# A change to a kernel

A Trainium2 kernel in raw Bass. Each change is traced through the code before it is run; then its result is given, and at the end why.

## The inputs

The reference program's inputs, by name, type and shape:

~~~text
x: float32 [6250, 128]
src: int32 [106250]
dst: int32 [106250]
edge_type_4: int32 [106250]
edge_weight: float32 [106250]
L0_gnn_W: float32 [128, 128]
L0_gnn_b: float32 [128]
L1_gnn_W1: float32 [4, 256, 128]
L1_gnn_b1: float32 [4, 128]
L1_gnn_W2: float32 [4, 128, 128]
L1_gnn_b2: float32 [4, 128]
L1_gnn_W_ih: float32 [384, 128]
L1_gnn_W_hh: float32 [384, 128]
L1_gnn_b_ih: float32 [384]
L1_gnn_b_hh: float32 [384]
~~~

## The kernel

This version passes the check below. Parts that the changes do not touch are left out, as marked.

~~~python
from contextlib import ExitStack
import numpy as np
import concourse.bass as bass
from concourse import mybir
from concourse.alu_op_type import AluOpType as ALU
F32 = mybir.dt.float32
BF16 = mybir.dt.bfloat16
I32 = mybir.dt.int32
ACT = mybir.ActivationFunctionType
AX = mybir.AxisListType.X
P = 128
WIN = 32
GT = 4
PR = 2
GP = GT // PR
NG = 4
UT = GT * NG
CW = 125
LAG = 4
FAR = 1.0e6
EPS = 1e-5
def gnn_program(nc, x, src, dst, etype, eweight, W0, b0, W1, b1, W2, b2, Wih, Whh, bih, bhh, out,
                force_general=False):
    N, D = x.shape
    E = src.shape[0]
    T = W1.shape[0]
    KEYS = WIN * T
    NCH = N // CW
    NTILE = -(-E // P)
    NB = -(-NTILE // UT)
    NT = NB * UT
    NBLK = 4
    PB = NT // PR // NBLK
    NCOL = NT + UT
    NW = -(-N // WIN)
# ... lines 36 to 41 stand in the diff
    p_tab = nc.dram_tensor("p_tab", [N, T * D], F32).ap()
    q_tab = nc.dram_tensor("q_tab", [NPAD, T * D], F32).ap()
    h_tab = nc.dram_tensor("h_tab", [NCH * P, CW], F32).ap()
    c_tab = nc.dram_tensor("c_tab", [NCH * T, CW], F32).ap()
    base_tab = nc.dram_tensor("base_tab", [NT // PR], I32).ap()
    p_rows = p_tab.rearrange("n (t d) -> (n t) d", t=T)
    q_rows = q_tab.rearrange("n (t d) -> (n t) d", t=T)
    with ExitStack() as ctx:
        def sb(name, shape, dt=F32):
            return ctx.enter_context(nc.sbuf_tensor(name, shape, dt))
        def sem(name):
            return ctx.enter_context(nc.semaphore(name))
        xs = sb("xs", [P, NCH, D])
        accs = sb("accs", [P, NPAD * T])
        acc0 = accs[:, 0:NPAD]
        cnt = accs[0:T, NPAD:2 * NPAD]
        A0 = 2 * NPAD
        def tmp(n, dt=F32):
# ... lines 60 to 68 stand in the diff
        w_t = sb("w_t", [P, NCOL])
        src_t = sb("src_t", [P, NCOL], I32)
        src4_t = sb("src4_t", [P, NCOL], I32)
        base_row = sb("base_row", [1, NT // PR], I32)
        base_f = sb("base_f", [PB, NBLK])
# ... lines 74 to 80 stand in the diff
        ones = sb("ones", [P, P])
        iota = sb("iota", [P, KEYS])
        w0t = sb("w0t", [P, D])
        w1a = sb("w1a", [P, T, D])
        w1b = sb("w1b", [P, T, D])
        w2 = sb("w2", [P, T, D])
        b2s = sb("b2s", [T, D])
        wih = sb("wih", [P, 3, D])
        whh = sb("whh", [P, 3, D])
        brow = sb("brow", [1, (1 + T) * D])
        b0r = sb("b0r", [P, D])
        b1r = sb("b1r", [P, T * D])
        bg_raw = sb("bg_raw", [6, D])
        bg = sb("bg", [P, 6])
        brz = sb("brz", [P, 2])
        G = sb("G", [P, NG, GT, D])
        rowno = sb("rowno", [P, 2, UT], I32)
        hot = sb("hot", [P, NG, GT, KEYS])
        hotT = sb("hotT", [P, 2, GT * P])
        rows = sb("rows", [P, 2, GT, D])
        qwin = sb("qwin", [P, NG, GP, D])
# ... lines 102 to 117 stand in the diff
        stf = st[:, :, :].rearrange("p a b -> p (a b)")
        gru = stf[:, 0:5 * CW].rearrange("p (a b) -> p a b", a=5)
# ... lines 120 to 129 stand in the diff
        class Steps:
            def __init__(self, key, names, ahead=1):
                self.sem, self.names, self.m, self.ahead = s[key], names.split(), len(names.split()), ahead
            def start(self, eng):
                eng.sem_inc(self.sem, self.ahead * self.m)
            def at(self, name, c, back=0):
                return c * self.m + ((self.ahead - back) * self.m + self.names.index(name) + 1)
            def wait(self, eng, name, c, back=0):
# ... lines 138 to 152 stand in the diff
        n_pair_last = E // (PR * P) - (NBLK - 1) * PB
        n_tail = E % (PR * P)
        assert 0 < n_tail and n_pair_last == PB - 1
        def bcast(ap, n):
# ... lines 157 to 180 stand in the diff
            eng.wait_ge(s["baseout"], 16)
            eng.dma_start(base_row[:, :], base_tab.rearrange("(a n) -> a n", a=1)).then_inc(s["basein"], 16)
            eng.wait_ge(s["qpad"], 1)
            half = (NPAD - N) // 2
            eng.dma_start(q_tab[N:N + half, :], zrows[0:half, :]).then_inc(s["mid_st"], 16)
            eng.dma_start(q_tab[N + half:NPAD, :], zrows[0:NPAD - N - half, :]).then_inc(s["upd_st"], 16)
        def act_prologue(eng):
            eng.wait_ge(s["const"], 5)
            def ld(to, ap):
                eng.dma_start(to, ap).then_inc(s["wload"], 16)
            ld(w_raw[:, 0, :], W0)
            ld(w_raw[:, 1:4, :], Wih.rearrange("(k p) d -> p k d", k=3))
            ld(w_raw[:, 4:7, :], Whh.rearrange("(k p) d -> p k d", k=3))
            ld(brow[:, 0:D], b0.rearrange("(a d) -> a d", a=1))
            ld(brow[:, D:], b1.rearrange("(a t) d -> a (t d)", a=1))
            ld(bg_raw[0:3, :], bih.rearrange("(k d) -> k d", k=3))
            ld(bg_raw[3:6, :], bhh.rearrange("(k d) -> k d", k=3))
            ld(w1a[:, :, :], W1[:, 0:D, :].rearrange("t f g -> f t g"))
# ... lines 199 to 204 stand in the diff
            eng.activation(whh[:, :, :].rearrange("p k d -> p (k d)"), pb[1][:, 0:3 * D], ACT.Copy)
            eng.activation(bg[:, :], pb[1][:, 384:390], ACT.Copy)
            eng.activation(b1r[:, :], pb[3][:, :], ACT.Copy)
            eng.activation(b0r[:, :], pb[2][:, 0:D], ACT.Copy).then_inc(s["sets"], 1)
        def act_edges(eng):
            for n, to in enumerate((src_t, rel_t, typ_t, w_t, src4_t, key_t)):
                eng.wait_ge(s["preT"], n + 1)
                b = 4 + 2 * (n % 2)
                half = NT // 2
                for k in range(2):
                    ins = eng.activation(
                        to[:, k * half:(k + 1) * half].rearrange("e (g p r) -> e g r p", g=NBLK // 2, r=PR),
                        pb[b + k][:, 0:half].rearrange("e (g r p) -> e g r p", g=NBLK // 2, r=PR), ACT.Copy)
                ins.then_inc(s["preC"], 1)
            eng.wait_ge(s["preC"], 6)
            eng.activation(src_t[:, NT:], src_t[:, 0:UT], ACT.Copy)
# ... lines 221 to 227 stand in the diff
                eng.transpose(pb[1][:, k * D:(k + 1) * D], w_raw[:, 4 + k, :], ident[:, :])
            eng.transpose(pb[1][:, 384:390], bg_raw[:, :], ident[0:6, 0:6])
# ... lines 230 to 239 stand in the diff
                b = 4 + 2 * (n % 2)
                for k in range(NBLK * PR):
                    c = k * PB % (NT // 2)
                    ins = eng.transpose(pb[b + 2 * k // (NBLK * PR)][:, c:c + PB],
                                        a[:, k // PR, k % PR * P:(k % PR + 1) * P], ident[0:PB, 0:PB])
                ins.then_inc(s["preT"], 1)
        def pool_prologue(eng):
            L = NBLK - 1
            eng.memset(dst_i[:, L, :], int(FAR)).then_inc(s["pads"], 1)
            eng.memset(src_i[:, L, :], 0).then_inc(s["pads"], 1)
            eng.memset(typ_i[:, L, :], 0).then_inc(s["pads"], 1)
            eng.memset(w_a[:, L, :], 0.0).then_inc(s["pads"], 1)
            eng.memset(ones[:, :], 1.0).then_inc(s["const"], 1)
            eng.wait_ge(s["const"], 1)
            eng.affine_select(out=ident[:, :], in_=ones[:, :], compare_op=ALU.is_equal, fill=0.0, base=0,
                              pattern=[[-1, P]], channel_multiplier=1).then_inc(s["const"], 1)
            eng.iota(iota[:, :], [[1, KEYS]], base=0, channel_multiplier=0,
                     allow_small_or_imprecise_dtypes=True).then_inc(s["const"], 1)
            eng.iota(tile_no[:, :], [[PR * PB, NBLK]], base=0, channel_multiplier=PR,
                     allow_small_or_imprecise_dtypes=True).then_inc(s["const"], 1)
# ... lines 260 to 418 stand in the diff
                    step(j, n, q, w, NG - q if last else NG)
                    if c is not None:
                        chunk(c, j * (UT // PR), q)
            def alone(c, pairs):
                for k in range(NG):
                    chunk(c, pairs, k)
            if general:
                with eng.Fori(0, NW) as w:
                    if sweep_start:
                        sweep_start(w * NB, w)
                    with eng.Fori(0, NB - 1) as j:
                        body(j, w * NB + j, w)
                    body(NB - 1, w * NB + (NB - 1), w, last=True)
                    if sweep_end:
                        sweep_end(w)
                with eng.Fori(0, NCH) as c:
# ... lines 435 to 445 left out
        class Group:
            def __init__(self, j, n, q, ahead=0):
# ... lines 448 to 452 left out
                turn = 1 if q + ahead < NG else 2
# ... lines 454 to 457 left out
        def pairs_in(eng, key, g, back=0, p=0):
            eng.wait_ge(s[key], g.pair + (RING * GP - back * GP + p))
        def bases(eng, j, w, first=0, many=UT // PR):
            if w is not None:
                return [w * WIN] * many
            _, v = nc.values_load_multi_w_load_instructions(
                base_row[0:1, bass.ds(j * (UT // PR) + first, many)], engines=[eng.engine], min_val=0, max_val=LASTB,
                skip_runtime_bounds_check_because="they were clamped to this range")
            return v
        def first_rownos(eng, layer_no, table, ev):
            eng.tensor_copy(rowno[:, layer_no, :], table[:, 0:UT]).then_inc(s[ev], NG)
        def next_rownos(eng, layer_no, table, ev, g):
            eng.tensor_copy(rowno[:, layer_no, g.slot * GT:(g.slot + 1) * GT],
                            table[:, bass.ds(g.col + UT, GT)]).then_inc(s[ev], 1)
        def sums_in(eng, key, pairs):
            eng.wait_ge(s[key], pairs + RING * GP)
        def l0_pool(eng, general):
            def sweep_end(w):
                eng.wait_ge(s["out0"], (w + 1) * (NB * NG) + RING)
                apart(eng)
                for k in s_g0:
                    eng.dma_reset(range(k.num, k.num + 1))
# ... lines 480 to 486 stand in the diff
                apart(eng)
                for t in range(GT):
                    k = g.slot * GT + t
                    eng.indirect_dma_start(G[:, g.slot, t, :], None, t0_tab,
                                           bass.IndirectOffsetOnAxis(rowno[:, 0, k:k + 1], 0)).then_inc(s_g0[g.slot], 16)
            layer(eng, general, step, lambda c, pairs, k: None, sweep_end=sweep_end)
        def l0_dve(eng, general):
            eng.sem_inc(s["hot0"], RING)
            eng.sem_inc(s["acc0"], RING * GP)
# ... lines 496 to 504 stand in the diff
                eng.tensor_tensor(typehot[:, g.slot], mid(iota[:, 0:T], GT), bcast(typ_t[:, cols], T), ALU.is_equal)
                eng.tensor_tensor(nodehot[:, g.slot], mid(iota[:, 0:WIN], GT), bcast(rel_t[:, cols], WIN),
                                  ALU.is_equal).then_inc(s["dv0"], 1)
                eng.wait_ge(s["dv0"], g.gi + 1)
                eng.tensor_tensor(nodew[:, g.slot], nodehot[:, g.slot], bcast(w_t[:, cols], WIN),
                                  ALU.mult).then_inc(s["hot0"], 1)
            AHEAD = 2
            base = {}
            def step(j, n, q, w, left):
# ... lines 514 to 518 left out
                eng.wait_ge(*grp("out0", g))
                next_rownos(eng, 0, src_t, "idx0", g)
                o = pb[g.two]
                for p in range(GP):
# ... lines 523 to 525 left out
                    eng.tensor_tensor(a, o[:, p * WIN:(p + 1) * WIN], a, ALU.add)
                    a = cnt[:, bass.ds(b, WIN)]
                    eng.tensor_tensor(a, o[0:T, 256 + p * WIN:256 + (p + 1) * WIN], a, ALU.add).then_inc(s["acc0"], 1)
# ... lines 529 to 531 left out
            def sweep_end(w):
                eng.wait_ge(s["hot0"], (w + 1) * (NB * NG) + RING)
                eng.tensor_scalar(rel_t[:, :], rel_t[:, :], float(-WIN), None, ALU.add).then_inc(s["shift"], 1)
                eng.wait_ge(s["shift"], w + 1)
            def chunk(c, pairs, k):
                xc = xs[0:CW, bass.ds(c, 1), :].rearrange("p a d -> p (a d)")
                if k == 0:
                    MP.wait(eng, "sumsT", c)
                    MA.wait(eng, "x1", c, 1)
                    MD.done(eng.tensor_tensor(x1s, pb[6][0:CW, 0:D], xc, ALU.add))
# ... lines 542 to 548 stand in the diff
            layer(eng, general, step, chunk, sweep_start, sweep_end)
            MA.wait(eng, "cnt", NCH - 1)
            MD.wait(eng, "q", NCH - 1)
            eng.memset(accs[:, 0:A0], 0.0).then_inc(s["zeroed"], 1)
        def l0_act(eng, general):
            MA.start(eng)
            def chunk(c, pairs, k):
                cols = bass.ds(c * CW, CW)
                if k == 0:
                    sums_in(eng, "acc0", pairs)
                    eng.wait_ge(s["mid_st"], c * 64 + 16)
                    MP.wait(eng, "sumsT", c, 1)
                    MA.done(eng.activation(st[:, 0, 0:CW], acc0[:, cols], ACT.Copy))
                    MA.done(eng.activation(g_cnt[:, :], cnt[:, cols], ACT.Copy))
# ... lines 563 to 569 stand in the diff
                if k == 2:
                    MP.wait(eng, "pq", c)
                    MA.done(eng.activation(st[0:CW, 1, :], pb[7][0:CW, :], ACT.Copy))
            layer(eng, general, lambda *a: None, chunk)
        def l0_pe(eng, general):
            eng.sem_inc(s["out0"], RING)
            MP.start(eng)
            eng.wait_ge(s["t0_done"], 2 * NH + 2)
            def step(j, n, q, w, left):
                g = Group(j, n, q)
                eng.wait_ge(*grp("hot0", g))
                eng.wait_ge(s_g0[g.slot], g.gathered)
                pairs_in(eng, "acc0", g, back=1)
                o = pb[g.two]
# ... lines 584 to 587 left out
                for t in range(GT):
                    p = t // PR
                    ins = eng.matmul(o[0:T, 256 + p * WIN:256 + (p + 1) * WIN], typehot[:, g.slot, t, :],
                                     nodehot[:, g.slot, t, :], start=t % PR == 0, stop=t % PR == PR - 1)
                ins.then_inc(s["out0"], 1)
            def sweep_end(w):
                eng.wait_ge(s["swept0"], w + 1)
            def chunk(c, pairs, k):
                if k == 0:
                    MA.wait(eng, "sums", c)
                    MD.wait(eng, "x1", c, 1)
                    MP.done(eng.transpose(pb[6][0:CW, 0:D], st[:, 0, 0:CW], ident[:, :]))
                if k == 1:
                    MD.wait(eng, "h", c)
                    MA.wait(eng, "hT", c, 1)
                    MP.done(eng.transpose(pb[6][:, 256:256 + CW], st[0:CW, 0, P:2 * P], ident[0:CW, 0:CW]))
                if k == 2:
                    MA.wait(eng, "hT", c)
                    MA.wait(eng, "p", c, 1)
                    MD.wait(eng, "q", c, 1)
# ... lines 608 to 611 left out
        def l0_sp(eng, general):
            def store(to, ap):
                eng.dma_start(to, ap).then_inc(s["mid_st"], 16)
            def chunk(c, pairs, k):
                if k == 0:
                    MA.wait(eng, "cnt", c)
                    store(c_tab[bass.ds(c * T, T), :], g_cnt[:, :])
                if k == 1:
                    MA.wait(eng, "hT", c)
                    store(h_tab[bass.ds(c * P, P), :], h1s[:, :])
                if k == 2:
                    MA.wait(eng, "p", c)
                    store(p_tab[bass.ds(c * CW, CW), :], st[0:CW, 1, :])
                    MD.wait(eng, "q", c)
# ... lines 626 to 628 left out
        def l1_pool(eng, general):
            def sweep_end(w):
                eng.wait_ge(s["out1"], (w + 1) * (NB * NG) + RING)
# ... lines 632 to 635 left out
                eng.sem_inc(s["swept1"], 1)
            eng.wait_ge(s["mid_st"], MID_STORED)
            R = (NW if general else 1) * NB * NG
            eng.wait_ge(s["out0"], R + RING)
            def step(j, n, q, w, left):
                g = Group(j, n, q)
                eng.wait_ge(s["idx1"], g.gi + 1)
                eng.wait_ge(*grp("sum1", g, NG))
                apart(eng)
                for t in range(GT):
                    k = g.slot * GT + t
                    eng.indirect_dma_start(G[:, g.slot, t, :], None, p_rows,
                                           bass.IndirectOffsetOnAxis(rowno[:, 1, k:k + 1], 0)).then_inc(s_g1[g.slot], 16)
            layer(eng, general, step, lambda c, pairs, k: None, sweep_end=sweep_end)
        def l1_sp(eng, general):
            eng.wait_ge(s["mid_st"], MID_STORED)
            eng.wait_ge(s["upd_st"], 16)
            def chunk(c, pairs, k):
                if k == 0:
                    UD.wait(eng, "diff", c, 1)
                    eng.dma_start(h1s[:, :], h_tab[bass.ds(c * P, P), :]).then_inc(s["upd_ld"], 16)
                    eng.dma_start(g_cnt[:, :], c_tab[bass.ds(c * T, T), :]).then_inc(s["upd_ld"], 16)
                if k == NG - 1:
                    UD.wait(eng, "out", c)
                    eng.dma_start(out[bass.ds(c * CW, CW), :], o_st[0:CW, :]).then_inc(s["upd_st"], 16)
# ... lines 661 to 664 left out
            def windows(g, first):
                eng.wait_ge(*grp("exp1", g, NG))
                for p in range(GP):
                    b = base["v"][(g.slot - first) * GP + p]
                    eng.dma_start(qwin[:, g.slot, p, :], q_rows[bass.ds(b * T, KEYS), :]).then_inc(s_q[g.slot], 16)
            def step(j, n, q, w, left):
# ... lines 671 to 681 left out
            eng.wait_ge(s["upd_st"], 16 * NCH + 16)
        def l1_dve(eng, general):
            eng.sem_inc(s["hot1"], RING)
            eng.sem_inc(s["sum1"], RING)
            eng.sem_inc(s["acc1"], RING * GP)
            UD.start(eng)
            first_rownos(eng, 1, src4_t, "idx1")
            eng.wait_ge(s["zeroed"], 2)
            def hots(g):
                eng.wait_ge(*grp("out1", g, NG))
                eng.tensor_tensor(hot[:, g.slot], mid(iota[:, :], GT), bcast(key_t[:, bass.ds(g.col, GT)], KEYS),
                                  ALU.is_equal).then_inc(s["hot1"], 1)
            def total(g):
                eng.wait_ge(*grp("exp1", g))
                eng.wait_ge(s_g1[g.slot], g.gathered)
                eng.wait_ge(*grp("out1", g, 2))
                eng.tensor_tensor(rows[:, g.two], pb[2 + g.two][:, :].rearrange("p (t d) -> p t d", d=D), G[:, g.slot],
                                  ALU.add).then_inc(s["sum1"], 1)
                next_rownos(eng, 1, src4_t, "idx1", g)
            base = {}
            def step(j, n, q, w, left):
# ... lines 703 to 709 left out
                eng.wait_ge(*grp("out1", g))
                for p in range(GP):
                    pairs_in(eng, "acc1", g, p=p)
                    a = accs[:, bass.ds(base["v"][q * GP + p] * T, KEYS)]
                    eng.tensor_tensor(a, pb[4 + g.two][:, p * KEYS:(p + 1) * KEYS], a, ALU.add).then_inc(s["acc1"], 1)
# ... lines 715 to 718 left out
            def sweep_end(w):
                eng.wait_ge(s["hot1"], (w + 1) * (NB * NG) + RING)
                eng.tensor_scalar(key_t[:, :], key_t[:, :], float(-KEYS), None, ALU.add).then_inc(s["shift"], 1)
                eng.wait_ge(s["shift"], w + (1 + NW))
                eng.wait_ge(s["swept1"], w + 1)
# ... lines 724 to 742 left out
        def l1_act(eng, general):
            eng.sem_inc(s["tc1"], RING)
            eng.sem_inc(s["relu1"], RING)
            UA.start(eng)
            eng.activation(tiny[:, 1:2], tiny[:, 0:1], ACT.Sigmoid)
            def hot_copy(g):
                eng.wait_ge(*grp("tr1", g))
                eng.wait_ge(*grp("exp1", g, 2))
                eng.activation(hotT[:, g.two, :], pb[g.two][:, :], ACT.Copy).then_inc(s["tc1"], 1)
            def relu(g):
                eng.wait_ge(*grp("sum1", g))
                eng.activation(rows[:, g.two], rows[:, g.two], ACT.Relu).then_inc(s["relu1"], 1)
            def step(j, n, q, w, left):
# ... lines 756 to 778 left out
        def l1_pe(eng, general):
            for k in ("tr1", "exp1", "out1"):
                eng.sem_inc(s[k], RING)
# ... lines 782 to 784 left out
            MD.wait(eng, "q", NCH - 1)
            MA.wait(eng, "p", NCH - 1)
            def turn(g):
                eng.wait_ge(*grp("hot1", g))
                eng.wait_ge(*grp("tc1", g, 2))
                for t in range(GT):
                    ins = eng.transpose(pb[g.two][:, t * P:(t + 1) * P], hot[:, g.slot, t, :], ident[:, :])
                ins.then_inc(s["tr1"], 1)
            def expand(g):
                eng.wait_ge(*grp("tc1", g))
                eng.wait_ge(s_q[g.slot], g.loaded)
                eng.wait_ge(*grp("sum1", g, 2))
                for t in range(GT):
                    ins = eng.matmul(pb[2 + g.two][:, t * D:(t + 1) * D], hotT[:, g.two, t * P:(t + 1) * P],
                                     qwin[:, g.slot, t // PR, :], start=True, stop=True)
                ins.then_inc(s["exp1"], 1)
            def sums(g):
                eng.wait_ge(*grp("relu1", g))
                pairs_in(eng, "acc1", g, back=1)
                for t in range(GT):
                    p = t // PR
                    ins = eng.matmul(pb[4 + g.two][:, p * KEYS:(p + 1) * KEYS], rows[:, g.two, t, :], hot[:, g.slot, t, :],
                                     start=t % PR == 0, stop=t % PR == PR - 1)
                ins.then_inc(s["out1"], 1)
            def step(j, n, q, w, left):
# ... lines 810 to 843 left out
        def choose(eng, programs):
            eng.wait_ge(s["prep"], 1)
            flag = nc.values_load(flag_i[0:1, 0:1], engines=[eng.engine], min_val=0, max_val=1)
# ... lines 847 to 859 left out
        def _(eng):
            act_prologue(eng)
            act_edges(eng)
            first_act(eng)
            choose(eng, [l0_act, l1_act])
        @block.tensor
        def _(eng):
            pe_prologue(eng)
            pe_edges(eng)
            first_pe(eng)
# ... lines 870 to 876 stand in the diff
        @block.gpsimd
        def _(eng):
            pool_prologue(eng)
            pool_edges(eng)
            choose(eng, [l0_pool, l1_pool])
_INS = ["x", "src", "dst", "edge_type_4", "edge_weight", "L0_gnn_W", "L0_gnn_b", "L1_gnn_W1", "L1_gnn_b1", "L1_gnn_W2",
        "L1_gnn_b2", "L1_gnn_W_ih", "L1_gnn_W_hh", "L1_gnn_b_ih", "L1_gnn_b_hh"]
# ... lines 884 to 896 left out
~~~

## The check

Each version is built for the chip and then run in the instruction-level simulator with its race detector on. The run must end, and the outputs must be finite and agree with the reference within bounds. A version can fail by a data race, a semaphore race, a deadlock, NaN or inf, wrong values, a read of memory that it has not written, or a refusal by the build. The simulator fills memory that was never written with NaN and refuses most reads of bytes that still belong to an earlier tile.

## Change 1, to the kernel above

~~~diff
--- before.py
+++ after.py
@@ -36,6 +36,7 @@
     NPAD = NW * WIN
     LASTB = NPAD - WIN
     PCH = 5
+    NH = NCH // (2 * PCH)
     assert NBLK * PB * PR == NT and PB <= P
     assert D == P and KEYS == P and NCH * CW == N and CW <= P and NCH % (2 * PCH) == 0
     t0_tab = nc.dram_tensor("t0_tab", [N, D], F32).ap()
@@ -60,9 +61,9 @@
             t = accs[0:PB, A0 + n * ECOL:A0 + (n + 1) * ECOL]
             return (t if dt == F32 else t.bitcast(dt)).rearrange("p (g e) -> p g e", g=NBLK)
         ECOL = NBLK * PR * P
-        assert A0 + 11 * ECOL <= NPAD * T
+        assert A0 + 10 * ECOL <= NPAD * T
         dst_i, src_i, typ_i = tmp(0, I32), tmp(1, I32), tmp(2, I32)
-        w_a, dst_a, src_a, typ_a, rel_a, key_a, src4_a, bad_a = (tmp(n) for n in range(3, 11))
+        w_a, src_a, typ_a, rel_a, key_a, src4_a, cap_a = (tmp(n) for n in range(3, 10))
         rel_t = sb("rel_t", [P, NCOL])
         key_t = sb("key_t", [P, NCOL])
         typ_t = sb("typ_t", [P, NCOL])
@@ -74,7 +75,10 @@
         base_i = sb("base_i", [PB, NBLK], I32)
         tile_no = sb("tile_no", [PB, NBLK])
         late = sb("late", [PB, NBLK])
-        badp = sb("badp", [P, 4])
+        top = sb("top", [PB, NBLK])
+        low = sb("low", [PB, NBLK])
+        bad = sb("bad", [PB, 3, NBLK])
+        badp = sb("badp", [P, 2])
         tiny = sb("tiny", [P, 2])
         flag_i = sb("flag_i", [1, 1], I32)
         ident = sb("ident", [P, P])
@@ -102,16 +106,19 @@
         nodehot = sb("nodehot", [P, NG, GT, WIN], BF16)
         nodew = sb("nodew", [P, NG, GT, WIN])
         typehot = sb("typehot", [P, NG, GT, T], BF16)
-        stats = sb("stats", [P, 2 * PCH, 6])
-        mv = sb("mv", [P, 2 * PCH, 2])
-        sd = sb("sd", [P, 2 * PCH])
-        rs = sb("rs", [P, 2 * PCH])
+        stats = sb("stats", [P, 1, 6])
+        mv = sb("mv", [P, 2])
+        sd = sb("sd", [P, 1])
+        rs = sb("rs", [P, 1])
         st = sb("st", [P, 3, T * D])
         h1s = sb("h1s", [P, CW])
         x1s = st[0:CW, 0, 2 * P:3 * P]
         h0t = st[:, :, :].rearrange("p a b -> p (a b)")[:, 0:2 * PCH * P].rearrange("p (a b) -> p a b", a=2)
         w_raw = qwin[:, :, :, :].rearrange("p a b d -> p (a b) d")[:, 0:7, :]
         zrows = rows[:, 0, :, :].rearrange("p t d -> p (t d)")
+        xstats = rows[0:CW, 1, :, :].rearrange("p t d -> p (t d)")[:, 0:NCH * 6].rearrange("p (c k) -> p c k", k=6)
+        shift0, var0, sd0, rs0 = (rows[0:CW, 1, :, :].rearrange("p t d -> p (t d)")[:, (6 + i) * NCH:(7 + i) * NCH]
+                                  for i in range(4))
         h0 = hot[:, :, :, :].rearrange("p a b k -> p (a b k)")
         t0s = G[:, :, :, :].rearrange("p a b k -> p (a b k)")
         g_cnt = sb("g_cnt", [T, CW])
@@ -120,10 +127,10 @@
         o_st = stf[:, 2 * T * D:2 * T * D + D]
         pb = [ctx.enter_context(nc.psum_tensor(f"bank{i}", [P, 512], F32)) for i in range(8)]
         s = {n: sem("s_" + n) for n in (
-            "x0 x1 edges pads const wload wT rows_in sets prep scan flagsum flag preT preC baseout basein fload qpad "
-            "ln_d ln_a ln_p t0_store0 t0_store1 last_t0 zeroed "
-            "t0_done t0_free xcopy dv dv0 wrap idx0 idx1 swept0 swept1 zero hot0 out0 acc0 hot1 tr1 tc1 exp1 sum1 relu1 out1 acc1 shift "
+            "dst_in edges pads const wload wT step sets prep scan flagsum stats0 preT preC baseout basein qpad "
+            "sqrt0 norm0 tr0 copy0 mm0 t0_done t0_store0 t0_store1 zeroed dv0 wrap idx0 idx1 swept0 swept1 zero hot0 out0 acc0 hot1 tr1 tc1 exp1 sum1 relu1 out1 acc1 shift "
             "mid_d mid_a mid_p mid_st upd_d upd_a upd_p upd_ld upd_st").split()}
+        s_x = [sem(f"s_x{i}") for i in range(NH)]
         s_g0 = [sem(f"s_gather0_{q}") for q in range(NG)]
         s_g1 = [sem(f"s_gather1_{q}") for q in range(NG)]
         s_q = [sem(f"s_qwin{q}") for q in range(NG)]
@@ -138,15 +145,12 @@
                 eng.wait_ge(self.sem, self.at(name, c, back))
             def done(self, ins):
                 ins.then_inc(self.sem, 1)
-        MD = Steps("mid_d", "x1 stats mean eps inv newton half rstd two h q")
+        MD = Steps("mid_d", "x1 stats mean eps inv twice half rstd h q")
         MA = Steps("mid_a", "sums cnt x1 sqrt hT p")
         MP = Steps("mid_p", "sumsT hT pq")
         UD = Steps("upd_d", "rh pre diff zdiff new out")
         UA = Steps("upd_a", "agg r z n")
         UP = Steps("upd_p", "agg gates outT")
-        LD = Steps("ln_d", "stats mean eps inv newton half rstd two h")
-        LA = Steps("ln_a", "sqrt hT")
-        LP = Steps("ln_p", "hT t0", 2)
         RING = 4
         def apart(eng):
             eng.nop(nofuse=True)
@@ -157,24 +161,29 @@
             return ap.unsqueeze(2).to_broadcast([ap.shape[0], ap.shape[1], n])
         def mid(ap, n):
             return ap.unsqueeze(1).to_broadcast([ap.shape[0], n, ap.shape[1]])
-        def load_edges(eng, ap, to):
+        def load_edges(eng, ap, to, pads, ev):
             W = PR * P
             cut = (NBLK - 1) * PB * W
-            eng.dma_start(to[:, 0:NBLK - 1, :], ap[0:cut].rearrange("(g p e) -> p g e", p=PB, e=W)).then_inc(s["edges"], 16)
-            eng.wait_ge(s["pads"], 4)
+            eng.dma_start(to[:, 0:NBLK - 1, :], ap[0:cut].rearrange("(g p e) -> p g e", p=PB, e=W)).then_inc(s[ev], 16)
+            eng.wait_ge(s["pads"], pads)
             eng.dma_start(to[0:n_pair_last, NBLK - 1, :],
-                          ap[cut:cut + n_pair_last * W].rearrange("(p e) -> p e", e=W)).then_inc(s["edges"], 16)
+                          ap[cut:cut + n_pair_last * W].rearrange("(p e) -> p e", e=W)).then_inc(s[ev], 16)
             eng.dma_start(to[n_pair_last:PB, NBLK - 1, 0:n_tail],
-                          ap[E - n_tail:E].rearrange("(a e) -> a e", a=1)).then_inc(s["edges"], 16)
-        EDGES_IN = 4 * 3 * 16
-        WLOADS = 12 * 16
+                          ap[E - n_tail:E].rearrange("(a e) -> a e", a=1)).then_inc(s[ev], 16)
+        DST_IN = 3 * 16
+        EDGES_IN = 3 * 3 * 16
+        WLOADS = 11 * 16
         def sp_prologue(eng):
-            for ap, to in ((dst, dst_i), (src, src_i), (etype, typ_i), (eweight, w_a)):
-                load_edges(eng, ap, to)
-            half = NCH // 2
-            for i, k in enumerate(("x0", "x1")):
-                eng.dma_start(xs[0:CW, i * half:(i + 1) * half, :],
-                              x[i * half * CW:(i + 1) * half * CW, :].rearrange("(c p) d -> p c d", p=CW)).then_inc(s[k], 16)
+            def load_x(i):
+                m = 2 * PCH
+                eng.dma_start(xs[0:CW, i * m:(i + 1) * m, :],
+                              x[i * m * CW:(i + 1) * m * CW, :].rearrange("(c p) d -> p c d", p=CW)).then_inc(s_x[i], 16)
+            load_edges(eng, dst, dst_i, 1, "dst_in")
+            load_x(0)
+            for n, (ap, to) in enumerate(((src, src_i), (etype, typ_i), (eweight, w_a))):
+                load_edges(eng, ap, to, n + 2, "edges")
+            for i in range(1, NH):
+                load_x(i)
             eng.wait_ge(s["prep"], 4)
             with nc.allow_non_contiguous_dma(reason="one small transposition of the bases"):
                 eng.dma_start(base_tab.rearrange("(g p) -> p g", p=PB), base_i[:, :]).then_inc(s["baseout"], 16)
@@ -199,6 +208,7 @@
             ld(w1b[:, :, :], W1[:, D:2 * D, :].rearrange("t f g -> f t g"))
             ld(w2[:, :, :], W2.rearrange("t f g -> f t g"))
             ld(b2s[:, :], b2)
+            eng.activation(tiny[:, 1:2], tiny[:, 0:1], ACT.Sqrt)
             eng.wait_ge(s["wT"], 1)
             eng.activation(w0t[:, :], pb[0][:, 0:D], ACT.Copy)
             eng.activation(wih[:, :, :].rearrange("p k d -> p (k d)"), pb[0][:, D:4 * D], ACT.Copy)
@@ -221,7 +231,9 @@
             eng.activation(src4_t[:, NT:], src4_t[:, 0:UT], ACT.Copy).then_inc(s["wrap"], 1)
         def pe_prologue(eng):
             eng.wait_ge(s["const"], 3)
-            eng.wait_ge(s["wload"], 11 * 16)
+            eng.wait_ge(s["scan"], 1)
+            eng.matmul(pb[4][:, 0:1], ones[0:PB, :], badp[0:PB, 0:1], start=True, stop=True).then_inc(s["flagsum"], 1)
+            eng.wait_ge(s["wload"], WLOADS)
             for k in range(4):
                 eng.transpose(pb[0][:, k * D:(k + 1) * D], w_raw[:, k, :], ident[:, :])
             for k in range(3):
@@ -230,10 +242,7 @@
             eng.matmul(pb[2][:, 0:D], ones[0:1, :], brow[:, 0:D], start=True, stop=True)
             eng.matmul(pb[3][:, :], ones[0:1, :], brow[:, D:], start=True, stop=True).then_inc(s["wT"], 1)
         def pe_edges(eng):
-            eng.wait_ge(s["scan"], 1)
-            eng.wait_ge(s["sets"], 1)
-            eng.matmul(pb[3][:, 0:1], ones[0:PB, :], badp[0:PB, 3:4], start=True, stop=True).then_inc(s["flagsum"], 1)
-            eng.wait_ge(s["prep"], 5)
+            eng.wait_ge(s["prep"], 6)
             for n, a in enumerate((src_a, rel_a, typ_a, w_a, src4_a, key_a)):
                 if n >= 2:
                     eng.wait_ge(s["preC"], n - 1)
@@ -260,159 +269,165 @@
             eng.memset(tiny[:, 0:1], 1.0).then_inc(s["const"], 1)
             eng.memset(zrows, 0.0).then_inc(s["qpad"], 1)
         def pool_edges(eng):
-            eng.wait_ge(s["edges"], EDGES_IN)
-            eng.tensor_copy(typ_a, typ_i).then_inc(s["dv"], 1)
-            eng.tensor_copy(src_a, src_i).then_inc(s["dv"], 1)
-            eng.tensor_copy(dst_a, dst_i).then_inc(s["dv"], 1)
-            eng.wait_ge(s["dv"], 2)
-            eng.tensor_scalar(src4_a, src_a, float(T), None, ALU.mult).then_inc(s["dv"], 1)
-            eng.wait_ge(s["dv"], 4)
-            eng.tensor_tensor(src4_a, src4_a, typ_a, ALU.add).then_inc(s["dv"], 1)
-            eng.memset(h0, 0.0).then_inc(s["zero"], 1)
             eng.memset(accs[:, 0:A0], 0.0).then_inc(s["zero"], 1)
-        def dve_edges(eng):
+            eng.wait_ge(s["preT"], 6)
+            eng.memset(accs[:, A0:], 0.0).then_inc(s["zeroed"], 1)
+        in_order = [0]
+        def seq(eng, ins):
+            in_order[0] += 1
+            ins.then_inc(s["step"], 1)
+            eng.wait_ge(s["step"], in_order[0])
+        def dve_scan(eng):
             eng.wait_ge(s["const"], 4)
-            eng.wait_ge(s["dv"], 5)
-            p = [0]
-            def seq(ins):
-                p[0] += 1
-                ins.then_inc(s["rows_in"], 1)
-                eng.wait_ge(s["rows_in"], p[0])
-            seq(eng.tensor_scalar(base_f[:, :], dst_a[:, :, 0], float(LASTB), None, ALU.min))
-            seq(eng.tensor_tensor(rel_a, dst_a, bcast(base_f[:, :], PR * P), ALU.subtract))
-            seq(eng.tensor_scalar(bad_a, rel_a, float(WIN) - 0.5, None, ALU.is_gt))
-            seq(eng.scalar_tensor_tensor(bad_a, rel_a, FAR / 2, bad_a, ALU.is_lt, ALU.mult))
-            seq(eng.tensor_reduce(badp[0:PB, 0:1], bad_a, mybir.AxisListType.XY, ALU.max))
-            seq(eng.tensor_scalar(bad_a, rel_a, -0.5, None, ALU.is_lt))
-            seq(eng.tensor_reduce(badp[0:PB, 1:2], bad_a, mybir.AxisListType.XY, ALU.max))
-            seq(eng.tensor_scalar(late[:, :], tile_no[:, :], CW / UT, -float(CW * (LAG - 1)) + 0.25, ALU.mult, ALU.add))
-            seq(eng.tensor_scalar(late[:, :], late[:, :], float(LASTB), None, ALU.min))
-            seq(eng.tensor_tensor(late[:, :], base_f[:, :], late[:, :], ALU.is_lt))
-            seq(eng.tensor_reduce(badp[0:PB, 2:3], late[:, :], AX, ALU.max))
-            seq(eng.tensor_reduce(badp[0:PB, 3:4], badp[0:PB, 0:3], AX, ALU.max))
+            eng.wait_ge(s["dst_in"], DST_IN)
+            eng.tensor_scalar(cap_a, dst_i, float(N - 1), None, ALU.min)
+            eng.tensor_reduce(low[:, :], dst_i, AX, ALU.min)
+            eng.tensor_scalar(late[:, :], tile_no[:, :], CW / UT, -float(CW * (LAG - 1)) + 0.25, ALU.mult, ALU.add)
+            seq(eng, eng.tensor_scalar(base_f[:, :], dst_i[:, :, 0], float(LASTB), None, ALU.min))
+            eng.tensor_reduce(top[:, :], cap_a, AX, ALU.max)
+            seq(eng, eng.tensor_scalar(late[:, :], late[:, :], float(LASTB), None, ALU.min))
+            eng.tensor_tensor(bad[:, 0, :], base_f[:, :], late[:, :], ALU.is_lt)
+            eng.tensor_tensor(bad[:, 1, :], low[:, :], base_f[:, :], ALU.is_lt)
+            seq(eng, eng.tensor_tensor(top[:, :], top[:, :], base_f[:, :], ALU.subtract))
+            seq(eng, eng.tensor_scalar(bad[:, 2, :], top[:, :], float(WIN) - 0.5, None, ALU.is_gt))
             if force_general:
-                seq(eng.tensor_scalar(badp[0:PB, 3:4], badp[0:PB, 3:4], 1.0, None, ALU.add))
-            eng.sem_inc(s["scan"], 1)
+                seq(eng, eng.tensor_scalar(bad[:, 2, :], bad[:, 2, :], 1.0, None, ALU.add))
+            eng.tensor_reduce(badp[0:PB, 0:1], bad[:, :, :], mybir.AxisListType.XY, ALU.max).then_inc(s["scan"], 1)
+        def dve_flag(eng):
             eng.wait_ge(s["flagsum"], 1)
-            seq(eng.tensor_scalar(badp[:, 0:1], pb[3][:, 0:1], 0.5, None, ALU.is_gt))
+            seq(eng, eng.tensor_scalar(badp[:, 0:1], pb[4][:, 0:1], 0.5, None, ALU.is_gt))
             eng.tensor_copy(flag_i[:, :], badp[0:1, 0:1]).then_inc(s["prep"], 1)
             eng.tensor_scalar(badp[:, 1:2], badp[:, 0:1], -1.0, 1.0, ALU.mult, ALU.add).then_inc(s["prep"], 1)
             eng.wait_ge(s["prep"], 2)
             eng.tensor_scalar(base_f[:, :], base_f[:, :], badp[0:PB, 1:2], None, ALU.mult).then_inc(s["prep"], 1)
             eng.wait_ge(s["prep"], 3)
             eng.tensor_copy(base_i[:, :], base_f[:, :]).then_inc(s["prep"], 1)
-            seq(eng.tensor_tensor(rel_a, dst_a, bcast(base_f[:, :], PR * P), ALU.subtract))
+        def dve_edges(eng):
+            eng.wait_ge(s["edges"], EDGES_IN)
+            eng.tensor_copy(src_a, src_i)
+            eng.tensor_copy(typ_a, typ_i)
+            seq(eng, eng.tensor_tensor(rel_a, dst_i, bcast(base_f[:, :], PR * P), ALU.subtract))
+            eng.scalar_tensor_tensor(src4_a, src_a, float(T), typ_a, ALU.mult, ALU.add).then_inc(s["prep"], 1)
             eng.scalar_tensor_tensor(key_a, rel_a, float(T), typ_a, ALU.mult, ALU.add).then_inc(s["prep"], 1)
             eng.wait_ge(s["sets"], 1)
-            eng.tensor_tensor(brz[:, :], bg[:, 0:2], bg[:, 3:5], ALU.add).then_inc(s["sets"], 1)
-        def ln_dve(eng, S, A, c, m, o, get, put):
-            for i in range(m):
-                if i == 0:
-                    apart(eng)
-                ins = eng.bn_stats(stats[0:CW, o + i, :], get(i))
-            S.done(ins)
+            eng.tensor_tensor(brz[:, :], bg[:, 0:2], bg[:, 3:5], ALU.add)
+        def ln_dve(eng, S, A, c, src_rows, to):
+            var, sq, r = mv[0:CW, 1:2], sd[0:CW, :], rs[0:CW, :]
+            apart(eng)
+            S.done(eng.bn_stats(stats[0:CW, 0, :], src_rows))
             S.wait(eng, "stats", c)
             apart(eng)
-            for i in range(m):
-                ins = eng.bn_aggr(mv[0:CW, o + i, :], stats[0:CW, o + i, :])
-            S.done(ins)
+            S.done(eng.bn_aggr(mv[0:CW, :], stats[0:CW, 0, :]))
             S.wait(eng, "mean", c)
-            var, sq, r = mv[0:CW, o:o + m, 1], sd[0:CW, o:o + m], rs[0:CW, o:o + m]
             S.done(eng.tensor_scalar(var, var, EPS, None, ALU.add))
             A.wait(eng, "sqrt", c)
             S.done(eng.reciprocal(r, sq))
             S.wait(eng, "inv", c)
-            S.done(eng.tensor_tensor(r, r, var, ALU.mult))
-            S.wait(eng, "newton", c)
-            S.done(eng.tensor_tensor(sq, r, sq, ALU.add))
+            S.done(eng.scalar_tensor_tensor(sq, r, var, sq, ALU.mult, ALU.add))
+            S.wait(eng, "twice", c)
+            S.done(eng.reciprocal(r, sq))
             S.wait(eng, "half", c)
-            S.done(eng.reciprocal(r, sq))
+            S.done(eng.tensor_scalar(r, r, 2.0, None, ALU.mult))
             S.wait(eng, "rstd", c)
-            S.done(eng.tensor_scalar(r, r, 2.0, None, ALU.mult))
-            S.wait(eng, "two", c)
-            for i in range(m):
-                ins = eng.tensor_scalar(put(i), get(i), mv[0:CW, o + i, 0:1], rs[0:CW, o + i:o + i + 1],
-                                        ALU.subtract, ALU.mult)
-            S.done(ins)
-        def ln_act(eng, S, D_, c, m, o):
+            S.done(eng.tensor_scalar(to, src_rows, mv[0:CW, 0:1], r, ALU.subtract, ALU.mult))
+        def ln_act(eng, S, D_, c):
             D_.wait(eng, "eps", c)
-            S.done(eng.activation(sd[0:CW, o:o + m], mv[0:CW, o:o + m, 1], ACT.Sqrt))
-        NH = NCH // (2 * PCH)
+            S.done(eng.activation(sd[0:CW, :], mv[0:CW, 1:2], ACT.Sqrt))
         HALF = PCH * P
-        def halves(eng, f):
+        def nodes(ap, m=PCH):
+            return ap.rearrange("p (i n) -> p i n", n=P)[:, 0:m, 0:CW]
+        def dve_stats(eng):
+            for c in range(NCH):
+                if c % (2 * PCH) == 0:
+                    eng.wait_ge(s_x[c // (2 * PCH)], 16)
+                ins = eng.bn_stats(xstats[:, c, :], xs[0:CW, c, :])
+            seq(eng, ins)
+            mean_e, m2_e, mean_o, m2_o = (xstats[:, :, i] for i in (1, 2, 4, 5))
+            eng.tensor_tensor(shift0, mean_e, mean_o, ALU.add)
+            eng.tensor_tensor(var0, m2_e, m2_o, ALU.add)
+            seq(eng, eng.tensor_tensor(rs0, mean_e, mean_o, ALU.subtract))
+            seq(eng, eng.scalar_tensor_tensor(rs0, rs0, 0.25, rs0, ALU.mult, ALU.mult))
+            seq(eng, eng.scalar_tensor_tensor(var0, var0, 1.0 / D, rs0, ALU.mult, ALU.add))
+            eng.tensor_scalar(var0, var0, EPS, None, ALU.add).then_inc(s["stats0"], 1)
+            eng.wait_ge(s["sqrt0"], 1)
+            seq(eng, eng.reciprocal(rs0, sd0))
+            seq(eng, eng.tensor_tensor(rs0, rs0, var0, ALU.mult))
+            seq(eng, eng.tensor_tensor(sd0, rs0, sd0, ALU.add))
+            seq(eng, eng.reciprocal(rs0, sd0))
+            eng.scalar_tensor_tensor(shift0, shift0, -1.0, rs0, ALU.mult, ALU.mult).then_inc(s["stats0"], 1)
+            eng.tensor_scalar(sd0, rs0, 2.0, None, ALU.mult).then_inc(s["stats0"], 1)
+        def lagged(eng, first, second):
+            first(0, 0)
+            with eng.Fori(0, NH - 1) as j:
+                first(j, 1)
+                second(j, 0)
+                first(j + 1, 0)
+                second(j, 1)
+            first(NH - 1, 1)
+            second(NH - 1, 0)
+            second(NH - 1, 1)
+        def first_act(eng):
+            eng.wait_ge(s["stats0"], 1)
+            eng.activation(sd0, var0, ACT.Sqrt).then_inc(s["sqrt0"], 1)
+            eng.wait_ge(s["stats0"], 3)
             with eng.Fori(0, NH) as j:
-                f(j)
-        def first_dve(eng):
-            LD.start(eng)
-            eng.sem_inc(s["t0_done"], 2)
-            def body(j):
                 for a in range(2):
                     c = j * 2 + a
-                    hc = lambda i: h0[0:CW, a * HALF + i * P:a * HALF + (i + 1) * P]
-                    eng.wait_ge(s["xcopy"], c + 1)
-                    ln_dve(eng, LD, LA, c, PCH, a * PCH, hc, hc)
-                for a in range(2):
-                    c = j * 2 + a
-                    LP.wait(eng, "t0", c)
-                    eng.wait_ge(s["t0_free"], c + 1)
-                    q = t0s[:, a * HALF:(a + 1) * HALF].rearrange("p (i d) -> p i d", d=D)
-                    eng.tensor_tensor(q[:, 0:4, :], pb[4 + 2 * a][:, :].rearrange("p (i d) -> p i d", d=D),
-                                      mid(b0r[:, :], 4), ALU.add)
-                    eng.tensor_tensor(q[:, 4, :], pb[5 + 2 * a][:, 0:D], b0r[:, :], ALU.add).then_inc(s["t0_done"], 1)
-            halves(eng, body)
-        def first_act(eng):
-            LA.start(eng)
-            eng.activation(tiny[:, 1:2], tiny[:, 0:1], ACT.Sqrt)
-            eng.wait_ge(s["x0"], 16)
-            eng.wait_ge(s["x1"], 16)
-            eng.wait_ge(s["zero"], 1)
-            def body(j):
-                for a in range(2):
-                    c = j * 2 + a
-                    LP.wait(eng, "hT", c, 2)
-                    eng.activation(h0[0:CW, a * HALF:(a + 1) * HALF],
-                                   xs[0:CW, bass.ds(c * PCH, PCH), :].rearrange("p c d -> p (c d)"),
-                                   ACT.Copy).then_inc(s["xcopy"], 1)
-                for a in range(2):
-                    c = j * 2 + a
-                    ln_act(eng, LA, LD, c, PCH, a * PCH)
-                    LP.wait(eng, "hT", c)
-                    LP.wait(eng, "t0", c, 2)
-                    eng.activation(h0t[:, a, 0:512], pb[2 * a][:, :], ACT.Relu)
-                    LA.done(eng.activation(h0t[:, a, 512:HALF], pb[2 * a + 1][:, 0:HALF - 512], ACT.Relu))
-            halves(eng, body)
+                    eng.wait_ge(s["tr0"], c + 1)
+                    for i in range(PCH):
+                        k = bass.ds(c * PCH + i, 1)
+                        ins = eng.activation(h0[0:CW, a * HALF + i * P:a * HALF + (i + 1) * P],
+                                             xs[0:CW, k, :].rearrange("p c d -> p (c d)"), ACT.Relu,
+                                             bias=shift0[:, k], scale=sd0[:, k])
+                    ins.then_inc(s["norm0"], 1)
         def first_pe(eng):
-            LP.start(eng)
+            eng.sem_inc(s["tr0"], 2)
+            eng.sem_inc(s["mm0"], 2)
             eng.wait_ge(s["sets"], 1)
             eng.wait_ge(s["preC"], 6)
-            def body(j):
-                for a in range(2):
-                    c = j * 2 + a
-                    LD.wait(eng, "h", c)
-                    LA.wait(eng, "hT", c, 1)
-                    for i in range(PCH):
-                        ins = eng.transpose(pb[2 * a + i // 4][:, (i % 4) * P:(i % 4 + 1) * P],
-                                            h0[:, a * HALF + i * P:a * HALF + (i + 1) * P], ident[:, :])
-                    LP.done(ins)
-                    LA.wait(eng, "hT", c)
-                    eng.wait_ge(s["t0_done"], c + 1)
-                    for i in range(PCH):
-                        ins = eng.matmul(pb[4 + 2 * a + i // 4][:, (i % 4) * P:(i % 4 + 1) * P],
-                                         h0t[:, a, i * P:(i + 1) * P], w0t[:, :], start=True, stop=True)
-                    LP.done(ins)
-            halves(eng, body)
+            def turn(j, a):
+                c = j * 2 + a
+                eng.wait_ge(s["norm0"], c + 1)
+                eng.wait_ge(s["copy0"], c + 1)
+                for i in range(PCH):
+                    ins = eng.transpose(pb[2 * a + i // 4][:, (i % 4) * P:(i % 4) * P + CW],
+                                        h0[0:CW, a * HALF + i * P:a * HALF + (i + 1) * P], ident[0:CW, 0:CW])
+                ins.then_inc(s["tr0"], 1)
+            def product(j, a):
+                c = j * 2 + a
+                eng.wait_ge(s["copy0"], c + 3)
+                eng.wait_ge(s["t0_done"], c + 1)
+                for i in range(PCH):
+                    ins = eng.matmul(pb[4 + 2 * a + i // 4][0:CW, (i % 4) * P:(i % 4 + 1) * P],
+                                     h0t[:, a, i * P:i * P + CW], w0t[:, :], start=True, stop=True)
+                ins.then_inc(s["mm0"], 1)
+            lagged(eng, turn, product)
+        def first_dve(eng):
+            eng.sem_inc(s["copy0"], 2)
+            eng.sem_inc(s["t0_done"], 2)
+            def copy(j, a):
+                c = j * 2 + a
+                eng.wait_ge(s["tr0"], c + 3)
+                eng.wait_ge(s["mm0"], c + 1)
+                eng.tensor_copy(nodes(h0t[:, a, 0:512], 4), nodes(pb[2 * a][:, :], 4))
+                eng.tensor_copy(h0t[:, a, 512:512 + CW], pb[2 * a + 1][:, 0:CW]).then_inc(s["copy0"], 1)
+            def add_b0(j, a):
+                eng.wait_ge(s["mm0"], j * 2 + (a + 3))
+                eng.wait_ge(s["t0_store%d" % a], j * 16 + 16)
+                q = t0s[0:CW, a * HALF:(a + 1) * HALF].rearrange("p (i d) -> p i d", d=D)
+                eng.tensor_tensor(q[:, 0:4, :], pb[4 + 2 * a][0:CW, :].rearrange("p (i d) -> p i d", d=D),
+                                  mid(b0r[0:CW, :], 4), ALU.add)
+                eng.tensor_tensor(q[:, 4, :], pb[5 + 2 * a][0:CW, 0:D], b0r[0:CW, :], ALU.add).then_inc(s["t0_done"], 1)
+            lagged(eng, copy, add_b0)
         def first_sp(eng):
-            eng.sem_inc(s["t0_free"], 2)
-            def body(j):
+            for a in range(2):
+                eng.sem_inc(s["t0_store%d" % a], 16)
+            with eng.Fori(0, NH) as j:
                 for a in range(2):
                     eng.wait_ge(s["t0_done"], j * 2 + (a + 3))
                     eng.dma_start(t0_tab[bass.ds((j * 2 + a) * (PCH * CW), PCH * CW), :].rearrange("(i p) d -> p i d", p=CW),
                                   t0s[0:CW, a * HALF:(a + 1) * HALF].rearrange("p (i d) -> p i d", d=D)
                                   ).then_inc(s["t0_store%d" % a], 16)
-                for a in range(2):
-                    eng.wait_ge(s["t0_store%d" % a], j * 16 + 16)
-                    eng.sem_inc(s["t0_free"], 1)
-            halves(eng, body)
         def layer(eng, general, step, chunk, sweep_start=None, sweep_end=None):
             def body(j, n, w, last=False, c=None):
                 for q in range(NG):
@@ -480,7 +495,7 @@
                     eng.sem_clear(k)
                 eng.sem_inc(s["swept0"], 1)
             for a in range(2):
-                eng.wait_ge(s["t0_store%d" % a], NH * 16)
+                eng.wait_ge(s["t0_store%d" % a], NH * 16 + 16)
             def step(j, n, q, w, left):
                 g = Group(j, n, q)
                 eng.wait_ge(s["idx0"], g.gi + 1)
@@ -496,9 +511,7 @@
             MD.start(eng)
             eng.wait_ge(s["wrap"], 1)
             first_rownos(eng, 0, src_t, "idx0")
-            eng.wait_ge(s["zero"], 2)
-            eng.wait_ge(s["preT"], 6)
-            eng.memset(accs[:, A0:], 0.0).then_inc(s["zeroed"], 1)
+            eng.wait_ge(s["zero"], 1)
             def hots(g):
                 cols = bass.ds(g.col, GT)
                 eng.wait_ge(*grp("out0", g, NG))
@@ -542,7 +555,7 @@
                     MD.wait(eng, "x1", c)
                 if k == 1:
                     MP.wait(eng, "hT", c, 1)
-                    ln_dve(eng, MD, MA, c, 1, 0, lambda i: x1s, lambda i: st[0:CW, 0, P:2 * P])
+                    ln_dve(eng, MD, MA, c, x1s, st[0:CW, 0, P:2 * P])
                 if k == 2:
                     MP.wait(eng, "pq", c)
                     MD.done(eng.tensor_tensor(st[0:CW, 2, :], pb[5][0:CW, :], b1r[0:CW, :], ALU.add))
@@ -563,7 +576,7 @@
                 if k == 1:
                     MD.wait(eng, "x1", c)
                     MA.done(eng.activation(xs[0:CW, bass.ds(c, 1), :].rearrange("p a d -> p (a d)"), x1s, ACT.Copy))
-                    ln_act(eng, MA, MD, c, 1, 0)
+                    ln_act(eng, MA, MD, c)
                     MP.wait(eng, "hT", c)
                     MP.wait(eng, "pq", c, 1)
                     MA.done(eng.activation(h1s[:, :], pb[6][:, 256:256 + CW], ACT.Relu))
@@ -870,7 +883,10 @@
             choose(eng, [l0_pe, l1_pe])
         @block.vector
         def _(eng):
+            dve_scan(eng)
+            dve_flag(eng)
             dve_edges(eng)
+            dve_stats(eng)
             first_dve(eng)
             eng.wait_ge(s["basein"], 16)
             choose(eng, [l0_dve, l1_dve])
~~~

### Trace

1. The hunks, in order.
- `NH = NCH // (2 * PCH)` moves up.
- `tmp` slots: `dst_a` and `bad_a` go, `cap_a` is slot 9.
- New tiles `top`, `low`, `bad`; `badp` becomes [P, 2].
- `stats`, `mv`, `sd`, `rs` shrink; `xstats`, `shift0`, `var0`, `sd0`, `rs0` alias `rows[0:CW, 1]`.
- Semaphore list changes; `s_x[i]` is new.
- `MD` goes from 11 steps to 10; `LD`, `LA`, `LP` go.
- `load_edges` takes its `pads` count and event; `WLOADS` is 11*16; `x` loads in NH parts.
- The Sqrt on `tiny` moves into `act_prologue`.
- The flag matmul moves to `pe_prologue`, into `pb[4]`; `pe_edges` waits `prep` >= 6.
- `pool_edges` now holds two `accs` memsets; DVE takes the casts; `dve_scan`, `dve_flag`, `dve_stats`, `lagged` are new; `first_*` are rewritten.
- `l0_pool` waits `NH * 16 + 16`; `l0_dve` waits `zero` >= 1; the `ln_*` calls change; the vector block gains three calls.

2. Edge loads. Pool increments `pads` in the order dst, src, typ, w. The loads wait 1, 2, 3, 4 before touching block L, so each follows its own memset. `dst_in` gets 3 DMAs = 48 = `DST_IN`, and `edges` gets 9 DMAs = 144 = `EDGES_IN`. Each `s_x[i]` gets one DMA and is waited at 16. `WLOADS`: 8 `ld` calls before the diff plus `w1b`, `w2`, `b2s` make 11, equal to the old `11 * 16` wait.

3. `dve_scan`. The Trainium skill, VectorE: DVE Perf Modes, warns that a read after a write on the same engine needs a semaphore. Each such pair is checked.
- `cap_a`, `low`, `late` are written, then `seq` on `base_f` waits for that later instruction, which retires them.
- `top` reads `cap_a` after that wait.
- `late` min is `seq`; `bad[0]` and `bad[1]` follow it; `top` subtract is `seq`; `bad[2]` is `seq`; the reduce increments `scan`.
- `tile_no` is the fourth `const` increment, and DVE waits `const` >= 4.

Values: pads are FAR, so `low` ignores them. `cap_a` clamps them to N-1. Only the last pair is padded. If its base is LASTB, then N-1-LASTB <= 31 and no flag rises. If its base is lower, the flag may rise and select the general path, which still has to give the right result.

4. Flag matmul in `pb[4]`. PE waits `scan` >= 1, writes `pb[4][:, 0:1]` and increments `flagsum`. DVE reads it under `seq` and then increments `prep`. `pe_edges` rewrites `pb[4]` only after `prep` >= 6. In `dve_flag`, `badp[:, 0:1]` is overwritten after `flagsum`, so the PE read is complete. Is there a cycle? ACT waits `wT`, PE waits `scan`, and `dve_scan` needs only Pool and SP, so none forms.

5. `prep` count. `dve_flag` gives 4, `src4_a` gives 5 and `key_a` gives 6. SP waits 4 (`base_i`), PE waits 6 and `choose` waits 1. Does PE know that `w_a` has landed? DVE waited `edges` >= 144 before increments 5 and 6. `src_a`, `typ_a` and `rel_a` are retired by the `seq` on `rel_a`. `base_f` was rewritten at `prep` 3 and waited. The `brz` write loses its increment, and the later `seq` in `dve_stats` retires it.

6. The aliases in `rows[:, 1]`. The row holds GT*D = 512 columns and the use is 10*NCH. NCH = N // CW = 6250 // 125 = 50, and the fit needs NCH <= 51. `dve_stats`: `bn_stats` for every chunk ends in `seq`. `shift0` and `var0` are retired by the `seq` on `rs0`. The variance is (M2e+M2o)/D + (mean_e - mean_o)²/4, correct for two halves of 64. The Trainium skill does not say what the six fields are, so indices 1, 2, 4, 5 rest on the layout count, mean, M2 per half.

`var0 + EPS` increments `stats0` to 1. ACT writes `sd0` and increments `sqrt0`, and DVE waits on it before reading `var0` again. With s' = var/s + s and `rs0` = 1/s', rstd = 2·`rs0` goes to `sd0`. The shift is -(2·mean)·`rs0` = -mean·rstd. ACT waits `stats0` >= 3 before reading both. Relu(x·rstd + shift) is elementwise, so applying it before the transpose matches the old order. The layer 1 write of `rows` comes far later, through `norm0` and PE.

7. First-phase pipeline, with c = 2j + a. Start values are 2 for `tr0`, `mm0`, `copy0`, `t0_done`, and 16 for each `t0_store`.
- ACT chunk c waits `tr0` >= c+1. For c=0,1 this is met by PE's +2. For c=2 the value 3 means turn 0 has read half 0.
- turn c waits `norm0` >= c+1 and `copy0` >= c+1, so copy c-2 has freed banks 2a and 2a+1.
- copy c waits `tr0` >= c+3 (turn c done) and `mm0` >= c+1 (product c-2 has read `h0t[:, a]`).
- product c waits `copy0` >= c+3 and `t0_done` >= c+1 (add c-2 has freed banks 4+2a, 5+2a).
- add c waits `mm0` >= c+3 and store >= 16j+16 (store of trip j-1 landed).

PE order is turn0, turn1, product0, turn2, product1 and so on. DVE order is copy0, copy1, add0, copy2, add1. turn2 needs copy0; copy2 needs product0; product2 needs add0. Every wait points backwards. On the last trip c = 2NH-1, `t0_done` ends at 2NH+2, matching the unchanged wait in `l0_pe`. The stores end at 16NH+16, matching `l0_pool`. One DMA per store semaphore is in flight, because add of trip j+1 waits for the store of trip j.

8. Removed `memset(h0)`. The transposes read only `h0[0:CW]`, which ACT wrote. The copy reads `nodes(...)[:, 0:4, 0:CW]` and `pb[2a+1][:, 0:CW]`, exactly the written columns. The matmul reads `h0t[:, a, i*P:i*P+CW]` and writes partitions 0:CW, and the add reads 0:CW. In layer 1 `hot[:, g.slot]` is written whole before it is read. Banks 0 to 3 are free after `sets` >= 1, and banks 4 to 7 after `preC` >= 6. ACT reads `xs` after `stats0`, which follows the DVE waits on all `s_x`.

9. `accs[:, A0:]` memset on Pool after `preT` >= 6. All temporaries were last read by DVE before `prep` 6 or by those transposes. `zeroed` still totals 2. `accs[:, 0:A0]` is disjoint from the temporaries and is covered by `zero` >= 1.

10. `ln_dve`. The steps done are x1, stats, mean, eps, inv, twice, half, rstd, h, q, ten in list order. The reciprocal waits `sqrt`, which follows `eps`. `var` is a fp32 [CW, 1] pointer scalar starting on partition 0 like both tensors. ACT read `var` and wrote `sq` before `sqrt`, which DVE waited on. `tiny[:, 0:1]` is the fifth `const` increment, and `act_prologue` waits 5.

11. Weighing. No printed line shows a certain fault. The possible ones are the field order of `bn_stats`, int32 operands in `tensor_reduce` and `tensor_tensor` (values below 2^24, converted to fp32), register-offset bias and scale operands, and the immediate start increments beside fresh waits. The riskiest new access is ACT overwriting `h0` while PE transposes it, closed by `eng.wait_ge(s["tr0"], c + 1)`. The forecast is a pass.

Verdict before the run: it passes the check (chance of passing: 62 in 100).

### Result

The version passed the check.

## Why change 1 passed

A near version failed with a data race:

~~~text
PsumBankConflict: PSUM bank conflict (core 0): PE WRITE(bank2) and the earlier DVE READ(bank2) both use PSUM bank 2, partitions 0-31, and nothing orders them: the earlier instruction is DVE instruction #12 and engine PE is only synchronized with DVE instructions through #11.
Prior Instruction I-3046 : DVE TensorScalarPtr wait:S[s_flagsum]>=1 out=[dt.float32@badp_set:[[2, 128], [1, 1]]] in=[dt.float32@bank2_set+256:[[512, 128], [1, 1]], 0.5] op0=AluOpType.is_gt reverse0=False op1=AluOpType.bypass reverse1=False apply_transpose=False is_tensor_scalar_addr=False is_scalar_tensor_tensor=False is_tensor_tensor_scan=False negate_second_output=False  update:S[s_step]++1
[cut]
~~~

From that version to this one:

~~~diff
--- before.py
+++ after.py
@@ -233,5 +233,5 @@
             eng.wait_ge(s["const"], 3)
             eng.wait_ge(s["scan"], 1)
-            eng.matmul(pb[2][:, 256:257], ones[0:PB, :], badp[0:PB, 0:1], start=True, stop=True).then_inc(s["flagsum"], 1)
+            eng.matmul(pb[4][:, 0:1], ones[0:PB, :], badp[0:PB, 0:1], start=True, stop=True).then_inc(s["flagsum"], 1)
             eng.wait_ge(s["wload"], WLOADS)
             for k in range(4):
@@ -296,5 +296,5 @@
         def dve_flag(eng):
             eng.wait_ge(s["flagsum"], 1)
-            seq(eng, eng.tensor_scalar(badp[:, 0:1], pb[2][:, 256:257], 0.5, None, ALU.is_gt))
+            seq(eng, eng.tensor_scalar(badp[:, 0:1], pb[4][:, 0:1], 0.5, None, ALU.is_gt))
             eng.tensor_copy(flag_i[:, :], badp[0:1, 0:1]).then_inc(s["prep"], 1)
             eng.tensor_scalar(badp[:, 1:2], badp[:, 0:1], -1.0, 1.0, ALU.mult, ALU.add).then_inc(s["prep"], 1)
~~~

The place where the near version broke was the flag matmul, now issued in `pe_prologue`. VectorE reads its result in `dve_flag` after `flagsum` >= 1. After the flag matmul, the rest of `pe_prologue` writes `pb[0]` to `pb[3]` with only the `wload` wait added, and no wait that covers this VectorE read.

The near version put the flag in `pb[2][:, 256:257]`. The message names the VectorE read of `bank2_set+256` and a later PE write to bank 2, partitions 0-31. That write is likely `eng.matmul(pb[2][:, 0:D], ones[0:1, :], brow[:, 0:D], ...)`; the printed part does not name it. Columns 0 to 127 and column 256 are disjoint. The rule, from the Trainium skill, PSUM — Partial Sum Buffer, is that two engines on one bank and quadrant collide even at different addresses, so the guard goes by bank. The message agrees.

With `pb[4][:, 0:1]`, the next PE write to that bank stands in `pe_edges` behind `eng.wait_ge(s["prep"], 6)`. All six `prep` increments come after the flag read, which `seq` waited out. ScalarE reads bank 4 only after `preT`.

The kernel before the change used `pb[3]`, where `eng.wait_ge(s["sets"], 1)` kept the matmul behind the `b1r` copy, and the bank's next writer, in `first_pe`, came after the `prep` wait. Neither version was run on a chip.

The trace in hindsight. Step 4 decided it: it followed `pb[4]` from the flag matmul to the read under `seq` and to the `prep` >= 6 wait before the next write. Step 11 ranked the `h0` overwrite as riskiest; the near run broke at the flag's bank instead. 

Step 6 rested on a guessed `bn_stats` field order. Step 11 listed int32 operands and register-offset bias and scale as doubts. The pass settles these for the build and the simulator only; on a chip they are not run.

To carry over. When a matmul moves earlier in the PE program, list every later PE write to its PSUM bank and find the wait that puts each behind the other engine's read. Disjoint columns in one bank and quadrant give no protection.
